# A change to a kernel

A Trainium2 kernel in raw Bass. Each change is traced through the code before it is run; then its result is given, and at the end why.

## The inputs

From the reference program:

~~~python
kernel_name = 'mk_cond_resid_d4_seqx_r4_e90b1c'
~~~

The reference program's inputs, by name, type and shape:

~~~text
x: float32 [128, 64, 1024]
itok_B_8_3872: int32 [128]
itok_B_0_15: int32 [128]
itok_B_6_15: int32 [128]
itok_B_0_2: int32 [128]
L0_cond_log_dt: float32 [64]
L0_cond_C: float32 [64, 64, 2]
L0_cond_log_A_real: float32 [64, 64]
L0_cond_A_imag: float32 [64, 64]
L0_cond_D: float32 [64]
L1_cond_weights: float32 [16, 64, 64]
L2_cond_base_weight: float32 [1024, 1024]
L2_cond_base_bias: float32 [1024]
L2_cond_lora_A_w: float32 [32, 16, 1024]
L2_cond_lora_B_w: float32 [32, 1024, 16]
L3_cond_W: float32 [1024, 1024]
L3_cond_lora_A: float32 [5, 1024, 32]
L3_cond_lora_B_w: float32 [1024, 32]
~~~

## The kernel

This version passes the check below. Parts that the changes do not touch are left out, as marked.

~~~python
import math
import concourse.bass as bass
from concourse import mybir
F32, F32R = mybir.dt.float32, mybir.dt.float32r
I32, U8 = mybir.dt.int32, mybir.dt.uint8
ALU = mybir.AluOpType
ACT = mybir.ActivationFunctionType
B, C, T = 128, 64, 1024
N = 64
P = 128
K8 = T // P
S1 = 16
A2N, R2 = 32, 16
L3N, R3 = 5, 32
AR, LR = A2N * R2, L3N * R3
G = 32
HB = T // 2
TILES = B // 2
KR = 2 * R2 + 2 * R3
# ... lines 20 to 22 left out
TWO_PI = 6.283184
LOG2E = 1.4426950408889634
LN2_HI, LN2_LO = 0.693145751953125, 1.4286068203094172e-06
QT = T // 4
# ... lines 27 to 38 left out
def program(nc, x, steps, cond, adapter, labeler, log_dt, ssm_c, log_a_real, a_imag, ssm_d,
            mix_w, w2, bias2, lora2_a, lora2_b, w3, lora3_a, lora3_b, out):
    base = (nc.sbuf_base + 63) // 64 * 64
    def at(name, shape, dtype, offset):
        size = math.prod(shape[1:]) * mybir.dt.size(dtype)
        assert base + offset + size <= LAYOUT_END, (name, base + offset + size)
        return nc.alloc_sbuf_tensor_at(name, shape, dtype, offset=base + offset), (offset + size + 31) // 32 * 32
    def f(ap):
        return ap.bitcast(F32)
# ... lines 48 to 61 left out
            raws.append(at(f"raw{start}_{i}", [P, HB], F32, o_w[i] + 4 * start)[0])
    ident, o = at("ident", [P, P], F32, o_fixed)
# ... lines 64 to 69 stand in the diff
    staged, o = [], o_st
    for i in range(2):
        t, o = at(f"staged{i}", [P, 2, K8, P], F32R, o)
# ... lines 73 to 79 stand in the diff
    phase, o = at("phase", [P, 6], F32, o)
# ... lines 81 to 87 stand in the diff
        t, o = at(name, [parts, cols], dtype, o)
        return t
    logs, exps = nat("logs", N + 1), nat("exps", N + 1)
    e_k, e_f, e_q, e_2k = (nat(f"e_{n}", N + 1) for n in "kfqs")
    e_i = nat("e_i", N + 1, I32)
# ... lines 93 to 113 stand in the diff
        p2[i], o = at(f"p2_{i}", [P, K8, P], F32, o)
    b2raw, o_b2 = at("b2raw", [P, K8, 3 * P], F32, o)
    b2_out, o = at("b2_out", [P, 2, T], F32R, o_b2)
# ... lines 117 to 123 stand in the diff
    fac_w, o_fac_t = at("fac_w", [P, C, G], F32, o_fac_w)
# ... lines 125 to 132 stand in the diff
        p2_late.append(t)
    assert o <= o_fac_t
    toep_raw, xt, ut, dt, toep, utf, tri = [], [], [], [], [], [], []
    o = o_rest
# ... lines 137 to 143 stand in the diff
                ("ut", ut, [P, 2, K8, P], F32R), ("dt", dt, [P, 2, 2, P], F32R), ("utf", utf, [P, 3, P], F32),
# ... lines 145 to 182 left out
    kern_d = nc.dram_tensor("kern_d", [C, T + P], F32).ap()
    x1_d = nc.dram_tensor("x1_d", [B, C, T], F32).ap()
    b2_d = nc.dram_tensor("b2_d", [A2N, R2, 2, T], F32).ap()
# ... lines 186 to 197 stand in the diff
    STAGED = [("d0", p2[0]), ("d4", p2[4])] + [(f"b2_{m}", b2raw[:, :, m * P:(m + 1) * P]) for m in range(3)] + [
        ("d1", p2[1]), ("d5", p2[5]), ("d2", p2[2]), ("d6", p2[6]), ("d3", p2_late[0]), ("d7", p2_late[1]), ("b2_3", b2raw3)]
    def target(name):
        return ps[ORDER[J[name]][1]]
    def done(name):
# ... lines 203 to 213 stand in the diff
    consts = sem("consts")
    chain = sem("chain")
    pchain = sem("pchain")
    base_ready = sem("base_ready")
    trig_in, trig_out = sem("trig_in"), sem("trig_out")
    part_ready = sem("part_ready")
    fac_sum, fac_mid = sem("fac_sum"), sem("fac_mid")
    fac_turns, fac_decay = sem("fac_turns"), sem("fac_decay")
# ... lines 222 to 236 stand in the diff
            eng.wait_ge(semaphore, value)
# ... lines 238 to 251 left out
    with nc.Block() as block:
        @block.sync
        def _(sp):
# ... lines 255 to 285 stand in the diff
            sp.wait_ge(job_free, freed("c"))
            sp.dma_start(c_d[0:AR].rearrange("(m p) n -> p m n", p=P), c_out[:]).then_inc(c_stored, 16)
            sp.dma_start(c_d[AR:AR + 1], c_row[:]).then_inc(c_stored, 16)
            sp.wait_ge(split_const, 4)
            sp.dma_start(row_d.unsqueeze(0), f(b2_out[0:1])).then_inc(const_stored, 16)
            sp.dma_start(b3_d, f(b2_out[B3_ROWS])).then_inc(const_stored, 16)
            sp.wait_ge(kern_ready, 1)
            sp.dma_start(kern_d[:, 0:T].rearrange("h (q r) -> q h r", q=G), kern[:]).then_inc(kern_stored, 16)
# ... lines 294 to 301 stand in the diff
                sp.dma_start(xt[u][:], x[:, bass.ds(4 * k + u, 1), :].squeeze(1)).then_inc(x_in[u], 16)
# ... lines 303 to 338 left out
                sp.wait_ge(x1_stored[u], 16 * GROUPS)
# ... lines 340 to 346 stand in the diff
            made = [0]
            def const(ins):
                made[0] += 1
                ins.then_inc(consts, 1)
                pool.wait_ge(consts, made[0])
# ... lines 352 to 372 stand in the diff
                ins.then_inc(pchain, 1)
                pool.wait_ge(pchain, steps_done[0])
            tt = nc.gpsimd.tensor_tensor
# ... lines 376 to 416 stand in the diff
                stage_low(n)
# ... lines 418 to 445 left out
            for half in range(2):
                rows = slice(C * half, C * half + C)
                link(tt(mix[rows], mix[rows], ident[rows, C * half:C * half + C].unsqueeze(1).to_broadcast([C, S1, C]), ALU.add))
        @block.scalar
        def _(act):
            copy = nc.scalar.activation
            def trig(to, scale, bias):
# ... lines 453 to 469 stand in the diff
                    act.wait_ge(job_done, done(STAGED[n - 2][0]))
                copy(staged[n % 2][:, 0], of[:], ACT.Copy).then_inc(staged_hi, 1)
            def lower_high(i):
                act.wait_ge(job_done, done(f"d{i}"))
                copy(quadrant(i, 0, M1), target(f"d{i}")[:, 0:HB], ACT.Copy).then_inc(d_hi, 1)
            def upper_high(i):
                t = target(f"d{i + 4}")
                act.wait_ge(job_done, done(f"d{i + 4}"))
                copy(quadrant(i, 0, M2), t[:, 0:HB], ACT.Copy).then_inc(d_hi, 1)
                act.wait_ge(d_raw, 4 * i + 3)
                copy(plain(i, 0, M3), t[:, HB:T], ACT.Copy).then_inc(d_hi, 1)
                copy(quadrant(i, 0, M5), raw_m5[i][:], ACT.Copy).then_inc(d_hi, 1)
                copy(plain(i, 0, M6), raw_m6[i][:], ACT.Copy).then_inc(d_hi, 1)
                copy(plain(i, 0, M7), raw_m7[i][:], ACT.Copy).then_inc(d_hi, 1)
                act.wait_ge(d_raw, 4 * i + 4)
                copy(quadrant(i, 0, M4), raw_m4[i][:], ACT.Copy).then_inc(d_hi, 1)
# ... lines 486 to 528 stand in the diff
            stage_high(8)
# ... lines 530 to 536 stand in the diff
            stage_high(10)
            act.wait_ge(staged_lo, 11)
            act.wait_ge(kern_stored, 32)
# ... lines 540 to 565 left out
        def _(dve):
            count = [0]
            def link(ins):
                count[0] += 1
                ins.then_inc(chain, 1)
# ... lines 571 to 578 stand in the diff
                link(ts(k, k, 127.0, None, ALU.min))
                link(stt(r, k, -LN2_HI, z, ALU.mult, ALU.add))
# ... lines 581 to 584 left out
                link(ts(ki, k, 127.0, None, ALU.add))
# ... lines 586 to 591 stand in the diff
            link(ts(decay[:], ar, step_time, -1.0, ALU.mult, ALU.mult))
            link(ts(angle[:], aim[:], step_time, None, ALU.mult))
            link(ts(turns[:], angle[:], 1.0 / (2 * math.pi), None, ALU.mult))
# ... lines 595 to 618 stand in the diff
            link(nc.vector.reciprocal(den[:], den[:]))
# ... lines 620 to 641 left out
            link(tt(both(3), twice(tmp), twice(tmp2), ALU.add))
# ... lines 643 to 662 stand in the diff
            def lower_low(i):
                t = target(f"d{i}")
                dve.wait_ge(job_done, done(f"d{i}"))
                nc.vector.tensor_copy(raw_m7[i][:], t[:, HB:T]).then_inc(d_raw, 1)
                dve.wait_ge(d_hi, 7 * i + 1)
                tt(quadrant(i, 1, M1), t[:, 0:HB], f(quadrant(i, 0, M1)), ALU.subtract)
                dve.wait_ge(d_raw, 4 * i + 1)
                tt(raw_m5[i][:], raw_m7[i][:], t[:, 0:HB], ALU.subtract).then_inc(job_free, 1)
            def upper_low(i):
                t = target(f"d{i + 4}")
                dve.wait_ge(job_done, done(f"d{i + 4}"))
                dve.wait_ge(job_free, freed(f"d{i}"))
                tt(raw_m6[i][:], t[:, HB:T], raw_m5[i][:], ALU.subtract).then_inc(d_raw, 1)
                tt(raw_m7[i][:], t[:, HB:T], raw_m7[i][:], ALU.subtract).then_inc(d_raw, 1)
                dve.wait_ge(d_raw, 4 * i + 3)
                dve.wait_ge(d_hi, 7 * i + 2)
                tt(raw_m4[i][:], t[:, 0:HB], raw_m6[i][:], ALU.subtract).then_inc(d_raw, 1)
                tt(quadrant(i, 1, M2), t[:, 0:HB], f(quadrant(i, 0, M2)), ALU.subtract)
                dve.wait_ge(d_hi, 7 * i + 3)
                tt(plain(i, 1, M3), t[:, HB:T], f(plain(i, 0, M3)), ALU.subtract).then_inc(job_free, 1)
# ... lines 683 to 691 left out
            def b2_low(m, to):
# ... lines 693 to 702 stand in the diff
            dve.wait_ge(job_done, done("a3a"))
            for h in range(2):
                nc.vector.tensor_copy(lora3_out[:, :, 3 * h:3 * h + 3, :].rearrange("p l c r -> p c l r"),
                                      target("a3a")[:, h * HB:h * HB + 3 * LR].rearrange("p (c l r) -> p c l r", c=3, l=L3N)
                                      ).then_inc(chain if h == 0 else job_free, 1)
            count[0] += 1
# ... lines 709 to 714 stand in the diff
            dve.wait_ge(fac_mid, 1)
# ... lines 716 to 719 left out
            dve.wait_ge(fac_turns, 2)
# ... lines 721 to 727 left out
            dve.wait_ge(job_done, done("c"))
            link(nc.vector.tensor_copy(c_out[:, 0:3], t[:, 0:3 * LR].rearrange("p (m n) -> p m n", m=3)))
            link(nc.vector.tensor_copy(c_out[:, 3], t[:, HB:HB + LR]))
# ... lines 731 to 745 stand in the diff
                                      target(f"k{i}")[0:G, :].rearrange("q (h r) -> q h r", r=G)).then_inc(job_free, 1)
# ... lines 747 to 765 stand in the diff
            dve.wait_ge(staged_lo, 11)
            dve.wait_ge(kern_stored, 32)
# ... lines 768 to 770 left out
            def transposed_low(k, u):
# ... lines 772 to 778 left out
                tt(udiff[:], ps[0][:, 0:QT].rearrange("p (i b) -> p i b", i=2), utf[u % 2][:, 0:2], ALU.subtract).then_inc(diff_ready, 1)
                dve.wait_ge(dt_hi, h + 1)
                tt(dt[u % 2][:, 1], udiff[:], f(dt[u % 2][:, 0]), ALU.subtract).then_inc(dt_lo, 1)
            def masked(k, u):
                h = 4 * k + u
                y, shared = ps[2 + u % 2], ps[1][:, (u % 2) * HB:(u % 2) * HB + QT]
# ... lines 785 to 791 stand in the diff
                tt(y[:, HB + QT:T], y[:, HB + QT:T], shared_in[:], ALU.subtract).then_inc(unfold_done, 1)
                dve.wait_ge(unfold_done, h + 1)
                dve.sem_inc(mask_begun, 1)
                nc.vector.copy_predicated(xt[u][:, HB:T], mask[:, HB:T], y[:, HB:T]).then_inc(x1_ready, 1)
# ... lines 796 to 809 left out
        def _(pe):
            mm = nc.tensor.matmul
            PASSES = ((0, 0), (0, 1), (1, 0))
            def job(name):
                j, to = J[name], ORDER[J[name]][1]
                users = [n for n, t in ORDER[:j] if t == to]
                if users and users[-1] == "par":
                    pe.wait_ge(part_ready, 1)
                elif users:
                    pe.wait_ge(job_free, freed(users[-1]))
                return ps[to]
# ... lines 821 to 825 left out
            def split_job(name, between=None):
                n = stages.index(name)
                t = job(name)
                pe.wait_ge(staged_lo, n + 1)
                for half in range(2):
                    cols = slice(half * HB, (half + 1) * HB)
                    for c in range(K8):
                        for a, b in PASSES:
                            ins = mm(t[:, cols], staged[n % 2][:, a, c, :], p3[:, c, b, cols],
                                     start=c == a == b == 0, stop=c == K8 - 1 and a == 1)
                    if half == 0 and between is not None:
                        between()
                ins.then_inc(job_done, 1)
            def chunk_of(t, n, c):
                for half in range(2):
                    cols = slice(half * HB, (half + 1) * HB)
                    for a, b in PASSES:
# ... lines 843 to 873 stand in the diff
                    n = i - first
# ... lines 875 to 884 stand in the diff
                            lambda c: a3raw[:, c, :])
# ... lines 886 to 899 stand in the diff
                for h in range(C // 2):
# ... lines 901 to 915 stand in the diff
                pe.wait_ge(x_in[u], 16 * k + 16)
# ... lines 917 to 921 left out
            def convolve(k, u):
# ... lines 923 to 941 left out
                for i in range(half_t):
                    to = HB if i >= 2 else HB + QT
# ... lines 944 to 994 left out
        sem(n) for n in ("h_part", "hrow_ready", "turned", "hc_ready", "adapted", "hs_hi", "hs_lo"))
# ... lines 996 to 1006 left out
    def h_table(half, m):
        start = (half * 4 + m) * WIDE + H_AT[m]
        cols = weights[:, :, start:start + KR]
# ... lines 1010 to 1025 left out
    with nc.Block() as block:
        @block.sync
        def _(sp):
            def load_x1(n, v):
                sp.dma_start(x1_in[v][:], x1_rows[bass.ds(2 * n + v, 1)].squeeze(0)).then_inc(x1_landed[v], 16)
            def load_c(v, a, l):
                for b in range(2):
                    rows = slice(b * (R2 + R3), b * (R2 + R3) + R2)
                    cols = bass.ds(l[b] * R3, R3)
                    sp.dma_start(c_gath[v][rows, H3], c_adapters[bass.ds(a[b], 1), :, cols].squeeze(0)).then_inc(c_landed[v], 16)
                    sp.dma_start(c_gath[v][KS + b:KS + b + 1, H3], c_d[AR:AR + 1, cols]).then_inc(c_landed[v], 16)
            def load_stack(v, a):
                for b in range(2):
                    row = b * (R2 + R3)
# ... lines 1040 to 1263 left out
        def _(pe):
            mm = nc.tensor.matmul
            PASSES = ((0, 0), (0, 1), (1, 0))
            QUARTERS = ((0, 0), (1, 0), (1, 1), (0, 1))
            def quarter(n, q):
                v, half = QUARTERS[q]
# ... lines 1270 to 1277 left out
            def turn(n, v):
# ... lines 1279 to 1285 left out
            def product(operand, m, shared, own, chunks, is_wide):
                for i in chunks:
                    for a, b in PASSES:
                        first, end = i == a == b == 0, i == K4 - 1 and a == 1
# ... lines 1290 to 1361 left out
            over_pairs(pe, pair)
# ... lines 1363 to 1376 stand in the diff
    program(nc, *args)
    r = run_bass_kernel_spmd(nc, [arrays], core_ids=[0])
    return r.results[0]["out_0"]
~~~

## The check

Each version is built for the chip and then run in the instruction-level simulator with its race detector on. The run must end, and the outputs must be finite and agree with the reference within bounds. A version can fail by a data race, a semaphore race, a deadlock, NaN or inf, wrong values, a read of memory that it has not written, or a refusal by the build. The simulator fills memory that was never written with NaN and refuses most reads of bytes that still belong to an earlier tile.

## Change 1, to the kernel above

~~~diff
--- before.py
+++ after.py
@@ -64,6 +64,7 @@
     index, o = at("index", [1, 3 * B], I32, o)
     mix, o_mask = at("mix", [P, S1, C], F32, o)
     b3t, _ = at("b3t", [P, T], F32, o)
+    waste = b3t
     mask, o_x = at("mask", [P, T], U8, o_mask)
     B3_ROWS = slice(2 * R2, KS)
     p3, o_st = at("p3", [P, K8, 2, T], F32R, o_x)
@@ -73,7 +74,6 @@
         staged.append(t)
     o_rest = o
     a3raw, o = at("a3raw", [P, K8, LR], F32, o)
-    b3_raw, o = at("b3_raw", [P, K8, R3], F32, o)
     b2raw3, o = at("b2raw3", [P, K8, P], F32, o)
     part, o = at("part", [P, 4, C], F32, o)
     grid, o = at("grid", [P, 2, G], F32, o)
@@ -81,7 +81,7 @@
     last, o = at("last", [G, 1], F32, o)
     dcol, o = at("dcol", [G, C], F32, o)
     bias_col, o = at("bias_col", [P, K8], F32, o)
-    bias_p3, o = at("bias_p3", [P, K8], F32, o)
+    ones, o = at("ones", [P, 1], F32, o)
     o = o_w[0]
     def nat(name, cols, dtype=F32, parts=C):
         nonlocal o
@@ -93,21 +93,20 @@
     aim, cri = nat("aim", N), nat("cri", 2 * N)
     decay, angle, em1, turns, frac, sin1, sinh, cosm1, zr, zi, den, nr, ni, tmp, tmp2 = (
         nat(f"n_{n}", N) for n in range(15))
-    par = nat("par", 4 * 2 * N)
     lens_i, lens = nat("lens_i", 1, I32, P), nat("lens", 1, parts=P)
-    bias8 = nat("bias8", P, parts=K8)
     zero = nat("zero", P)
     ramp = nat("ramp", T, parts=P)
-    waste = nat("waste", T, parts=P)
     assert o <= o_w[1]
     p2, o = [None] * K8, o_w[1]
     for i in (1, 5):
         p2[i], o = at(f"p2_{i}", [P, K8, P], F32, o)
-    lora_a_raw, o_c = at("lora_a_raw", [P, AR // P, T], F32, o)
+    o_c = o
     for i in (0, 4, 3, 7):
         p2[i], o = at(f"p2_{i}", [P, K8, P], F32, o)
+    b3_in, o = at("b3_in", [P, T], F32, o)
     c_out, o = at("c_out", [P, AR // P, LR], F32, o_c)
     c_row, o = at("c_row", [1, LR], F32, o)
+    par, o = at("par", [C, 4 * 2 * N], F32, o_c + 4 * (4 * K8 * P + T))
     assert o <= o_w[2]
     o = o_w[2]
     for i in (2, 6):
@@ -117,7 +116,7 @@
     lora3_out, _ = at("lora3_out", [P, L3N, K8, R3], F32, o_b2)
     o_late = o_w[4 - 1] + 4 * BLOCK - 4 * K8 * T
     assert o <= o_late
-    w3_raw, o = at("w3_raw", [P, K8, T], F32, o_late)
+    p3_raw, o = at("p3_raw", [P, K8, T], F32, o_late)
     assert o == o_fixed
     fac_u, o_fac_v = at("fac_u", [P, C, G], F32, o_late)
     fac_v, o_fac_w = at("fac_v", [P, C, G], F32, o_fac_v)
@@ -125,8 +124,6 @@
     fac_t, o = at("fac_t", [P, C, G], F32, o_fac_t)
     kern, _ = at("kern", [G, C, G], F32, o_fac_t)
     assert o <= o_fixed
-    lora2_out, o = at("lora2_out", [P, A2N, K8, R2], F32, o_late)
-    assert o <= o_fac_w
     p2_late, o = [], o_fac_w
     for i in (3, 7):
         t, o = at(f"p2_late{i}", [P, K8, P], F32, o)
@@ -137,7 +134,7 @@
     for name, to, shape, dtype in (("toep_raw0", toep_raw, [P, TOEP + TFOLD], F32), ("xt0", xt, [P, T], F32)):
         t, o = at(name, shape, dtype, o)
         to.append(t)
-    assert o <= o_rest + 4 * (K8 * LR + K8 * R3 + K8 * P)
+    assert o <= o_rest + 4 * (K8 * LR + K8 * P) + 4 * 4 * C
     o = o_x
     for i in range(2):
         for name, to, shape, dtype in (
@@ -186,12 +183,12 @@
     c_d = nc.dram_tensor("c_d", [AR + 1, LR], F32).ap()
     b3_d = nc.dram_tensor("b3_d", [R3, 2, T], F32).ap()
     row_d = nc.dram_tensor("row_d", [2, T], F32).ap()
-    a2_d = nc.dram_tensor("a2_d", [A2N, P, K8 * R2], F32).ap()
+    a2_d = lora2_a
     a3_d = nc.dram_tensor("a3_d", [L3N, P, K8 * R3], F32).ap()
-    ORDER = [(f"t{i}", 1 + i % 3) for i in range(K8)] + [
-        ("d0", 0), ("par", 1), ("d4", 3), ("a3a", 2), ("a3b", 1), ("b2_0", 0), ("b2_1", 3), ("b2_2", 2),
-        ("c", 1), ("row", 0), ("b3", 3), ("k0", 2), ("k1", 1), ("la0", 0), ("la1", 3), ("la2", 2), ("la3", 1),
-        ("d1", 0), ("d5", 3), ("d2", 2), ("d6", 0), ("d3", 1), ("d7", 2), ("b2_3", 3)]
+    ORDER = [
+        ("d0", 0), ("d4", 3), ("a3a", 2), ("a3b", 1), ("par", 0), ("b2_0", 3), ("b2_1", 2), ("b2_2", 1),
+        ("c", 0), ("row", 3), ("d1", 2), ("d5", 1), ("k0", 0), ("k1", 3),
+        ("d2", 2), ("d6", 0), ("d3", 1), ("d7", 2), ("b2_3", 3)]
     J = {name: j for j, (name, _) in enumerate(ORDER)}
     JOBS = len(ORDER)
     BLOCKS = (0, 4, 1, 5, 2, 6, 3, 7)
@@ -203,11 +200,11 @@
         return J[name] + 1
     def freed(name):
         return J[name] + 1 if J[name] < J["par"] else J[name]
-    SMALL, LATER = 3, 8
-    CONSTS = 7 + 12 + 1
+    SMALL, LATER = 3, 7
+    CONSTS = 7 + 1 + 12 + 1
     sem = nc.alloc_semaphore
-    in_small, in_later, in_la, in_b2, in_b2_3, in_a3, in_b3, in_mix = (
-        sem(f"in_{n}") for n in ("small", "later", "la", "b2", "b2_3", "a3", "b3", "mix"))
+    in_small, in_later, in_b2, in_b2_3, in_a3, in_b3, in_mix = (
+        sem(f"in_{n}") for n in ("small", "later", "b2", "b2_3", "a3", "b3", "mix"))
     in_w3 = [sem(f"in_w3_{i}") for i in range(K8)]
     in_w2 = [sem(f"in_w2_{i}") for i in range(K8)]
     in_late = [sem(f"in_late{i}") for i in range(2)]
@@ -222,15 +219,17 @@
     fac_arg, fac_sin, fac_exp = sem("fac_arg"), sem("fac_sin"), sem("fac_exp")
     factors = sem("factors")
     w3_ready, p2_ready = sem("w3_ready"), sem("p2_ready")
-    job_done, job_hi = sem("job_done"), sem("job_hi")
+    job_done = sem("job_done")
+    p3_hi, p3_lo = sem("p3_hi"), sem("p3_lo")
     job_free = sem("job_free")
     d_hi, d_raw = sem("d_hi"), sem("d_raw")
     staged_hi, staged_lo = sem("staged_hi"), sem("staged_lo")
     kern_ready, kern_stored = sem("kern_ready"), sem("kern_stored")
+    nat_done, biased = sem("nat_done"), sem("biased")
     split_const, const_stored = sem("split_const"), sem("const_stored")
     bias_ready = sem("bias_ready")
     b2_hi, b2_stored = sem("b2_hi"), sem("b2_stored")
-    c_stored, a2_stored, a3_stored = sem("c_stored"), sem("a2_stored"), sem("a3_stored")
+    c_stored, a3_stored = sem("c_stored"), sem("a3_stored")
     p3_part = sem("p3_part")
     def ready(eng, semaphore, value):
         if not isinstance(value, int) or value > 0:
@@ -255,31 +254,22 @@
             for to, of in ((logs[:, 0:N], log_a_real), (logs[:, N:N + 1], log_dt.unsqueeze(1)), (aim[:], a_imag)):
                 sp.dma_start(to, of).then_inc(in_small, 16)
             def load_p2(to, i, landed):
-                cols = slice(i * P, (i + 1) * P)
-                sp.dma_start(to[:], w2.rearrange("(c p) t -> p c t", p=P)[:, :, cols]).then_inc(landed, 16)
-            for i in range(K8):
-                cols = slice(i * P, (i + 1) * P)
-                sp.dma_start(w3_raw[:, :, cols], w3.rearrange("(c p) d -> p c d", p=P)[:, :, cols]).then_inc(in_w3[i], 16)
-                if i == 1:
-                    load_p2(p2[0], 0, in_w2[0])
-                    sp.wait_ge(consts, 7)
-                    sp.dma_start(kern_d[:, T:T + P], zero[:]).then_inc(kern_stored, 16)
-            for i in BLOCKS[1:]:
+                sp.dma_start(to[:], w2[i].rearrange("p (c t) -> p c t", c=K8)).then_inc(landed, 16)
+            load_p2(p2[0], 0, in_w2[0])
+            for c in range(K8):
+                sp.dma_start(p3_raw[:, c], w3[:, c * T:(c + 1) * T]).then_inc(in_w3[c], 16)
+            load_p2(p2[4], 4, in_w2[4])
+            sp.dma_start(a3raw[:], lora3_a.rearrange("p (c n) -> p c n", c=K8)).then_inc(in_a3, 16)
+            for i in BLOCKS[2:]:
                 load_p2(p2[i], i, in_w2[i])
-            for c in range(K8):
-                sp.dma_start(a3raw[:, c, :].rearrange("p (l r) -> p l r", r=R3),
-                             lora3_a.rearrange("l (c p) r -> c p l r", p=P)[c]).then_inc(in_a3, 16)
-            b2_in = lora2_b.rearrange("a (c p) r -> c p a r", p=P)
-            split = 3 * P // R2
-            for c in range(K8):
-                sp.dma_start(b2raw[:, c, :].rearrange("p (a r) -> p a r", r=R2), b2_in[c, :, 0:split]).then_inc(in_b2, 16)
-            for c in range(K8):
-                sp.dma_start(b2raw3[:, c, :].rearrange("p (a r) -> p a r", r=R2), b2_in[c, :, split:A2N]).then_inc(in_b2_3, 16)
-            sp.dma_start(b3_raw[:], lora3_b.rearrange("(c p) r -> p c r", p=P)).then_inc(in_b3, 16)
+            split = K8 * 3 * P
+            sp.dma_start(b2raw[:], lora2_b[:, 0:split].rearrange("p (c n) -> p c n", c=K8)).then_inc(in_b2, 16)
+            sp.dma_start(b2raw3[:], lora2_b[:, split:].rearrange("p (c n) -> p c n", c=K8)).then_inc(in_b2_3, 16)
+            sp.dma_start(b3_in[B3_ROWS], lora3_b).then_inc(in_b3, 16)
+            sp.wait_ge(consts, CONSTS)
+            sp.dma_start(kern_d[:, T:T + P], zero[:]).then_inc(kern_stored, 16)
             sp.wait_ge(job_free, freed("a3b"))
             sp.dma_start(a3_d.rearrange("l p n -> p l n"), lora3_out[:].rearrange("p l c r -> p l (c r)")).then_inc(a3_stored, 16)
-            sp.wait_ge(job_done, done("a3b"))
-            sp.dma_start(lora_a_raw[:], lora2_a.rearrange("(c a) r t -> (a r) c t", c=AR // P)).then_inc(in_la, 16)
             for m in range(3):
                 sp.wait_ge(job_free, freed(f"b2_{m}"))
                 sp.dma_start(b2_rows[m * P:(m + 1) * P], f(b2_out[:])).then_inc(b2_stored, 16)
@@ -294,8 +284,6 @@
             sp.wait_ge(job_done, done("k1"))
             for v in range(2):
                 load_p2(p2_late[v], (3, 7)[v], in_late[v])
-            sp.wait_ge(job_free, freed("la3"))
-            sp.dma_start(a2_d.rearrange("a p n -> p a n"), lora2_out[:].rearrange("p a c r -> p a (c r)")).then_inc(a2_stored, 16)
             def load_x(k, u):
                 if not isinstance(k, int) or k > 0:
                     sp.wait_ge(x1_stored[u], 16 * k)
@@ -340,7 +328,6 @@
             sp.wait_ge(b2_stored, 16 * (AR // P))
             sp.wait_ge(c_stored, 32)
             sp.wait_ge(const_stored, 32)
-            sp.wait_ge(a2_stored, 16)
             sp.wait_ge(a3_stored, 16)
         @block.gpsimd
         def _(pool):
@@ -352,21 +339,23 @@
             const(nc.gpsimd.memset(ident[:], 0.0))
             const(nc.gpsimd.affine_select(ident[:], ident[:], pattern=[[-1, P]], base=0, channel_multiplier=1,
                                           compare_op=ALU.not_equal, fill=1.0))
-            const(nc.gpsimd.iota(grid[:, 0, :], pattern=[[-G, G]], base=G * (G - 1), channel_multiplier=0,
-                                 allow_small_or_imprecise_dtypes=True))
-            const(nc.gpsimd.iota(grid[:, 1, :], pattern=[[-1, G]], base=G - 1, channel_multiplier=0,
-                                 allow_small_or_imprecise_dtypes=True))
-            const(nc.gpsimd.memset(last[:], 0.0))
-            const(nc.gpsimd.affine_select(last[:], last[:], pattern=[[0, 1]], base=1 - G, channel_multiplier=1,
-                                          compare_op=ALU.not_equal, fill=1.0))
-            const(nc.gpsimd.memset(zero[:], 0.0))
-            for half, turns3 in enumerate(((0.25, 0.5, 0.25), (0.5, 0.75, 0.0))):
-                for j, turn in enumerate(turns3):
-                    const(nc.gpsimd.memset(phase[64 * half:64 * half + 64, j:j + 1], turn))
-                    const(nc.gpsimd.memset(phase[64 * half:64 * half + 64, 3 + j:4 + j], turn * TWO_PI))
-            const(nc.gpsimd.iota(ramp[:], pattern=[[1, T]], base=0, channel_multiplier=0,
-                                 allow_small_or_imprecise_dtypes=True))
-            assert made[0] == CONSTS
+            def later_consts():
+                const(nc.gpsimd.iota(grid[:, 0, :], pattern=[[-G, G]], base=G * (G - 1), channel_multiplier=0,
+                                     allow_small_or_imprecise_dtypes=True))
+                const(nc.gpsimd.iota(grid[:, 1, :], pattern=[[-1, G]], base=G - 1, channel_multiplier=0,
+                                     allow_small_or_imprecise_dtypes=True))
+                const(nc.gpsimd.memset(last[:], 0.0))
+                const(nc.gpsimd.affine_select(last[:], last[:], pattern=[[0, 1]], base=1 - G, channel_multiplier=1,
+                                              compare_op=ALU.not_equal, fill=1.0))
+                const(nc.gpsimd.memset(zero[:], 0.0))
+                const(nc.gpsimd.memset(ones[:], 1.0))
+                for half, turns3 in enumerate(((0.25, 0.5, 0.25), (0.5, 0.75, 0.0))):
+                    for j, turn in enumerate(turns3):
+                        const(nc.gpsimd.memset(phase[64 * half:64 * half + 64, j:j + 1], turn))
+                        const(nc.gpsimd.memset(phase[64 * half:64 * half + 64, 3 + j:4 + j], turn * TWO_PI))
+                const(nc.gpsimd.iota(ramp[:], pattern=[[1, T]], base=0, channel_multiplier=0,
+                                     allow_small_or_imprecise_dtypes=True))
+                assert made[0] == CONSTS
             steps_done = [0]
             def link(ins):
                 steps_done[0] += 1
@@ -376,41 +365,49 @@
             def stage_low(n):
                 pool.wait_ge(staged_hi, n + 1)
                 tt(staged[n % 2][:, 1], STAGED[n][1][:], f(staged[n % 2][:, 0]), ALU.subtract).then_inc(staged_lo, 1)
-            def w3_identity(i):
+            def p3_identity(i):
                 pool.wait_ge(in_w3[i], 16)
-                block_of = w3_raw[:, i, i * P:(i + 1) * P]
+                block_of = p3_raw[:, i, i * P:(i + 1) * P]
                 tt(block_of, block_of, ident[:], ALU.add).then_inc(w3_ready, 1)
             def p2_identity(to, i, landed):
                 pool.wait_ge(landed, 16)
                 tt(to[:, i, :], to[:, i, :], ident[:], ALU.add).then_inc(p2_ready, 1)
-            for i in range(K8):
-                w3_identity(i)
-                if i == 1:
-                    p2_identity(p2[0], 0, in_w2[0])
-                if i == 2:
-                    stage_low(0)
-            for i in BLOCKS[1:]:
+            p2_identity(p2[0], 0, in_w2[0])
+            p3_identity(0)
+            stage_low(0)
+            for i in range(1, K8):
+                p3_identity(i)
+            p2_identity(p2[4], 4, in_w2[4])
+            later_consts()
+            stage_low(1)
+            for i in BLOCKS[2:]:
                 p2_identity(p2[i], i, in_w2[i])
-                if i == 1:
-                    stage_low(1)
             def across(j):
                 return part[:, j, :].unsqueeze(2).to_broadcast([P, C, G])
             def steps_of(j):
                 return grid[:, j, :].unsqueeze(1).to_broadcast([P, C, G])
+            pool.wait_ge(biased, 2)
+            link(tt(waste[:], p3_raw[:, 0, :], p3_raw[:, 1, :], ALU.add))
+            for c in range(2, K8):
+                pool.wait_ge(biased, c + 1)
+                ins = tt(waste[:], waste[:], p3_raw[:, c, :], ALU.add)
+                if c < K8 - 1:
+                    link(ins)
+            ins.then_inc(bias_ready, 1)
+            stage_low(2)
+            stage_low(3)
             pool.wait_ge(part_ready, 1)
+            pool.wait_ge(p3_lo, K8)
             pool.wait_ge(bias_ready, 1)
-            pool.wait_ge(job_done, done("t7"))
             tt(fac_v[:], across(1), steps_of(0), ALU.mult).then_inc(fac_turns, 1)
             tt(fac_t[:], across(0), steps_of(0), ALU.mult).then_inc(fac_decay, 1)
-            stage_low(2)
             pool.wait_ge(fac_exp, 1)
             pool.wait_ge(fac_sin, 1)
             link(tt(fac_u[:], fac_u[:], fac_t[:], ALU.mult))
+            stage_low(4)
             tt(fac_u[:], fac_u[:], across(2), ALU.mult).then_inc(fac_sum, 1)
-            stage_low(3)
             pool.wait_ge(fac_arg, 2)
             tt(fac_v[:], across(1), steps_of(1), ALU.mult).then_inc(fac_turns, 1)
-            stage_low(4)
             pool.wait_ge(fac_mid, 1)
             tt(fac_t[:], across(0), steps_of(1), ALU.mult).then_inc(fac_decay, 1)
             for n in range(5, len(STAGED)):
@@ -453,17 +450,16 @@
                 nc.scalar.activation(to, to, ACT.Sin, scale=scale, bias=bias).then_inc(fac_sin, 1)
             for to, of in ((cri[:], ssm_c.rearrange("h n c -> h (n c)")), (lens_i[:], steps.unsqueeze(1)),
                            (dcol[:], ssm_d.unsqueeze(0).to_broadcast([G, C])),
-                           (bias8[:], bias2.rearrange("(c p) -> c p", p=P)),
+                           (bias_col[:], bias2),
                            (index[:, 0:B], cond.unsqueeze(0)), (index[:, B:2 * B], adapter.unsqueeze(0)),
-                           (index[:, 2 * B:3 * B], labeler.unsqueeze(0)),
-                           (b3t[:], bias2.unsqueeze(0).to_broadcast([P, T]))):
+                           (index[:, 2 * B:3 * B], labeler.unsqueeze(0))):
                 act.dma_start(to, of).then_inc(in_later, 16)
             def stage_high(n):
                 name, of = STAGED[n]
                 if name == "b2_3":
-                    act.wait_ge(in_b2_3, 16 * K8)
+                    act.wait_ge(in_b2_3, 16)
                 elif name[0] == "b":
-                    act.wait_ge(in_b2, 16 * K8)
+                    act.wait_ge(in_b2, 16)
                 else:
                     act.wait_ge(p2_ready, (1, 2, 0, 0, 0, 3, 4, 5, 6, 9, 10)[n])
                 if n >= 2:
@@ -486,43 +482,46 @@
             def b2_high(m, to):
                 act.wait_ge(job_done, done(f"b2_{m}"))
                 copy(to[:, 0], target(f"b2_{m}"), ACT.Copy).then_inc(b2_hi, 1)
+            stage_high(0)
             for i in range(K8):
-                act.wait_ge(job_done, done(f"t{i}"))
-                copy(p3[:, i, 0, :], target(f"t{i}"), ACT.Copy).then_inc(job_hi, 1)
-                if i == 0:
-                    act.wait_ge(trig_in, 1)
-                    nc.scalar.activation(sin1[:], frac[:], ACT.Sin, scale=TWO_PI).then_inc(trig_out, 1)
-                    nc.scalar.activation(sinh[:], frac[:], ACT.Sin, scale=TWO_PI / 2).then_inc(trig_out, 1)
-                if i == 1:
-                    stage_high(0)
+                act.wait_ge(w3_ready, i + 1)
+                copy(p3[:, i, 0, :], p3_raw[:, i, :], ACT.Copy).then_inc(p3_hi, 1)
             stage_high(1)
+            act.wait_ge(trig_in, 1)
+            nc.scalar.activation(sin1[:], frac[:], ACT.Sin, scale=TWO_PI).then_inc(trig_out, 1)
+            nc.scalar.activation(sinh[:], frac[:], ACT.Sin, scale=TWO_PI / 2).then_inc(trig_out, 1)
+            act.wait_ge(in_later, 16 * LATER)
+            for i in range(K8):
+                act.wait_ge(p3_lo, i + 1)
+                nc.scalar.activation(p3_raw[:, i, :], p3_raw[:, i, :], ACT.Identity, scale=bias_col[:, i:i + 1]).then_inc(biased, 1)
             act.wait_ge(kern_stored, 16)
-            act.wait_ge(part_ready, 1)
-            act.wait_ge(bias_ready, 1)
+            act.wait_ge(nat_done, 1)
             lower_high(0)
+            upper_high(0)
+            stage_high(2)
+            stage_high(3)
             act.wait_ge(fac_decay, 1)
             nc.scalar.activation(fac_t[:], fac_t[:], ACT.Exp).then_inc(fac_exp, 1)
             act.wait_ge(fac_arg, 1)
             trig(fac_u[:], -TWO_PI, phase[:, 3:4])
-            stage_high(2)
             act.wait_ge(fac_arg, 2)
             trig(fac_w[:], -TWO_PI, phase[:, 4:5])
-            upper_high(0)
-            stage_high(3)
             act.wait_ge(a3_stored, 16)
             b2_high(0, b2_out)
             stage_high(4)
+            act.wait_ge(b2_stored, 16)
+            b2_high(1, b2_out)
+            stage_high(5)
             act.wait_ge(fac_decay, 2)
             nc.scalar.activation(fac_t[:], fac_t[:], ACT.Exp).then_inc(fac_exp, 1)
             act.wait_ge(fac_arg, 3)
             trig(fac_w[:], -TWO_PI, phase[:, 5:6])
-            for m in (1, 2):
-                act.wait_ge(job_done, done(f"b2_{m}"))
-                act.wait_ge(b2_stored, 16 * m)
-                b2_high(m, b2_out)
-                stage_high(m + 4)
+            act.wait_ge(b2_stored, 32)
+            b2_high(2, b2_out)
+            stage_high(6)
             act.wait_ge(staged_lo, 7)
             act.wait_ge(c_stored, 32)
+            act.wait_ge(split_const, 4)
             lower_high(1)
             stage_high(7)
             upper_high(1)
@@ -530,7 +529,6 @@
             act.wait_ge(staged_lo, 9)
             act.wait_ge(b2_stored, 48)
             act.wait_ge(const_stored, 32)
-            act.wait_ge(a2_stored, 16)
             lower_high(2)
             stage_high(9)
             upper_high(2)
@@ -571,8 +569,8 @@
                 dve.wait_ge(chain, count[0])
             tt, ts, stt = nc.vector.tensor_tensor, nc.vector.tensor_scalar, nc.vector.scalar_tensor_tensor
             def p3_low(i):
-                dve.wait_ge(job_hi, i + 1)
-                tt(p3[:, i, 1, :], target(f"t{i}"), f(p3[:, i, 0, :]), ALU.subtract).then_inc(job_free, 1)
+                dve.wait_ge(p3_hi, i + 1)
+                tt(p3[:, i, 1, :], p3_raw[:, i, :], f(p3[:, i, 0, :]), ALU.subtract).then_inc(p3_lo, 1)
             def exp_parts(z, k, r, q, two_k, ki):
                 link(ts(k, z, LOG2E, ROUND, ALU.mult, ALU.add))
                 link(ts(k, k, ROUND, -126.0, ALU.subtract, ALU.max))
@@ -586,6 +584,8 @@
                 link(ts(two_k.bitcast(I32), ki, 23, None, ALU.logical_shift_left))
             dve.wait_ge(in_small, 16 * SMALL)
             exp_parts(logs[:], e_k[:], e_f[:], e_q[:], e_2k[:], e_i[:])
+            for i in range(K8):
+                p3_low(i)
             link(tt(e_q[:], e_q[:], e_2k[:], ALU.mult))
             link(tt(exps[:], e_q[:], e_2k[:], ALU.add))
             ar, step_time = exps[:, 0:N], exps[:, N:N + 1]
@@ -595,24 +595,16 @@
             link(ts(tmp[:], turns[:], ROUND, ROUND, ALU.add, ALU.subtract))
             dve.wait_ge(chain, count[0])
             tt(frac[:], turns[:], tmp[:], ALU.subtract).then_inc(trig_in, 1)
-            p3_low(0)
-            p3_low(1)
             exp_parts(decay[:], e_k[:, 0:N], e_f[:, 0:N], e_q[:, 0:N], e_2k[:, 0:N], e_i[:, 0:N])
             link(tt(e_q[:, 0:N], e_q[:, 0:N], e_2k[:, 0:N], ALU.mult))
             link(ts(e_f[:, 0:N], e_2k[:, 0:N], 1.0, None, ALU.subtract))
             link(tt(em1[:], e_q[:, 0:N], e_f[:, 0:N], ALU.add))
-            p3_low(2)
-            p3_low(3)
-            p3_low(4)
             dve.wait_ge(trig_out, 2)
             link(tt(tmp[:], sinh[:], sinh[:], ALU.mult))
             link(ts(cosm1[:], tmp[:], -2.0, None, ALU.mult))
             link(stt(zr[:], cosm1[:], 1.0, em1[:], ALU.add, ALU.mult))
             link(tt(zr[:], zr[:], cosm1[:], ALU.add))
             link(stt(zi[:], em1[:], 1.0, sin1[:], ALU.add, ALU.mult))
-            p3_low(5)
-            p3_low(6)
-            p3_low(7)
             link(tt(tmp[:], ar, ar, ALU.mult))
             link(tt(den[:], aim[:], aim[:], ALU.mult))
             link(tt(den[:], den[:], tmp[:], ALU.add))
@@ -643,20 +635,7 @@
             nc.vector.tensor_copy(lens[:], lens_i[:]).then_inc(base_ready, 1)
             dve.wait_ge(base_ready, 1)
             dve.wait_ge(consts, CONSTS)
-            link(ts(mask[:], ramp[:], lens[:], None, ALU.is_lt))
-            mask_made = count[0]
-            def bias_products(first, end):
-                for c in range(first, end):
-                    link(nc.vector.tensor_tensor_reduce(out=waste[:], in0=w3_raw[:, c, :], in1=b3t[:], scale=1.0, scalar=0.0,
-                                                        op0=ALU.mult, op1=ALU.add, accum_out=bias_p3[:, c:c + 1]))
-            dve.wait_ge(w3_ready, K8)
-            bias_products(0, 2)
-            dve.wait_ge(job_done, done("par"))
-            t = target("par")
-            link(nc.vector.tensor_copy(part[:], t[:, 0:4 * C].rearrange("p (j h) -> p j h", j=4)))
-            nc.vector.tensor_copy(bias_col[:], t[:, 4 * C:4 * C + K8]).then_inc(part_ready, 1)
-            bias_products(2, K8)
-            nc.vector.memset(waste[:, 0:1], 0.0).then_inc(bias_ready, 1)
+            ts(mask[:], ramp[:], lens[:], None, ALU.is_lt).then_inc(nat_done, 1)
             def reduced(to, of, j):
                 link(ts(to, of, phase[:, j:j + 1], ROUND, ALU.add, ALU.add))
                 stt(to, to, ROUND, of, ALU.subtract, ALU.subtract).then_inc(fac_arg, 1)
@@ -693,10 +672,8 @@
                 dve.wait_ge(b2_hi, m + 1)
                 tt(to[:, 1], target(f"b2_{m}"), f(to[:, 0]), ALU.subtract).then_inc(job_free, 1)
             dve.wait_ge(kern_stored, 16)
+            dve.wait_ge(nat_done, 1)
             lower_low(0)
-            dve.wait_ge(fac_turns, 1)
-            reduced(fac_u[:], fac_v[:], 0)
-            reduced(fac_w[:], fac_v[:], 1)
             upper_low(0)
             def across(j):
                 return part[:, j, :].unsqueeze(2).to_broadcast([P, C, G])
@@ -709,6 +686,12 @@
             dve.wait_ge(job_done, done("a3b"))
             nc.vector.tensor_copy(lora3_out[:, :, 6:8, :].rearrange("p l c r -> p c l r"),
                                   target("a3b")[:, 0:2 * LR].rearrange("p (c l r) -> p c l r", c=2, l=L3N)).then_inc(job_free, 1)
+            dve.wait_ge(job_done, done("par"))
+            nc.vector.tensor_copy(part[:], target("par")[:, 0:4 * C].rearrange("p (j h) -> p j h", j=4)).then_inc(part_ready, 1)
+            dve.wait_ge(part_ready, 1)
+            dve.wait_ge(fac_turns, 1)
+            reduced(fac_u[:], fac_v[:], 0)
+            reduced(fac_w[:], fac_v[:], 1)
             dve.wait_ge(fac_exp, 1)
             dve.wait_ge(fac_sin, 2)
             tt(fac_w[:], fac_w[:], fac_t[:], ALU.mult).then_inc(fac_mid, 1)
@@ -731,15 +714,20 @@
             nc.vector.tensor_copy(c_row[:], t[0:1, HB + LR:HB + 2 * LR]).then_inc(job_free, 1)
             dve.wait_ge(job_done, done("row"))
             nc.vector.tensor_copy(b3t[0:1], target("row")[0:1, :]).then_inc(job_free, 1)
-            dve.wait_ge(job_done, done("b3"))
-            ts(b3t[B3_ROWS], target("b3")[0:R3, :], 0.5, None, ALU.mult).then_inc(job_free, 1)
-            dve.wait_ge(job_free, freed("b3"))
+            dve.wait_ge(in_b3, 16)
+            link(ts(b3_in[B3_ROWS], b3_in[B3_ROWS], 0.5, None, ALU.mult))
+            dve.wait_ge(job_free, freed("row"))
             dve.wait_ge(b2_stored, 48)
-            for rows in (slice(0, 1), B3_ROWS):
-                nc.vector.tensor_copy(b2_out[rows, 0], b3t[rows]).then_inc(split_const, 1)
+            for rows, of in ((slice(0, 1), b3t), (B3_ROWS, b3_in)):
+                nc.vector.tensor_copy(b2_out[rows, 0], of[rows]).then_inc(split_const, 1)
             dve.wait_ge(split_const, 2)
-            for rows in (slice(0, 1), B3_ROWS):
-                tt(b2_out[rows, 1], b3t[rows], f(b2_out[rows, 0]), ALU.subtract).then_inc(split_const, 1)
+            for rows, of in ((slice(0, 1), b3t), (B3_ROWS, b3_in)):
+                tt(b2_out[rows, 1], of[rows], f(b2_out[rows, 0]), ALU.subtract).then_inc(split_const, 1)
+            dve.wait_ge(split_const, 4)
+            dve.wait_ge(staged_lo, 7)
+            dve.wait_ge(c_stored, 32)
+            lower_low(1)
+            upper_low(1)
             for i in range(2):
                 dve.wait_ge(job_done, done(f"k{i}"))
                 nc.vector.tensor_copy(kern[:, i * C // 2:(i + 1) * C // 2, :],
@@ -747,19 +735,10 @@
             dve.wait_ge(job_free, freed("k1"))
             link(ts(dcol[:], dcol[:], 1.0, last[:], ALU.add, ALU.mult))
             tt(kern[:, :, G - 1], kern[:, :, G - 1], dcol[:], ALU.add).then_inc(kern_ready, 1)
-            for i in range(4):
-                dve.wait_ge(job_done, done(f"la{i}"))
-                nc.vector.tensor_copy(lora2_out[:, :, 2 * i:2 * i + 2, :].rearrange("p a c r -> p c a r"),
-                                      target(f"la{i}").rearrange("p (c a r) -> p c a r", c=2, a=A2N)).then_inc(job_free, 1)
-            dve.wait_ge(staged_lo, 7)
-            dve.wait_ge(c_stored, 32)
-            lower_low(1)
-            upper_low(1)
             sums_low(0)
             sums_low(1)
             dve.wait_ge(staged_lo, 9)
             dve.wait_ge(const_stored, 32)
-            dve.wait_ge(a2_stored, 16)
             lower_low(2)
             upper_low(2)
             sums_low(2)
@@ -785,7 +764,7 @@
                 dve.wait_ge(conv_done, h + 1)
                 ready(dve, unfold_done, h)
                 nc.vector.tensor_copy(shared_in[:], shared).then_inc(shared_out, 1)
-                dve.wait_ge(chain, mask_made)
+                dve.wait_ge(nat_done, 1)
                 nc.vector.copy_predicated(xt[u][:, 0:HB], mask[:, 0:HB], y[:, 0:HB])
                 dve.wait_ge(shared_out, h + 1)
                 tt(y[:, HB:HB + QT], y[:, HB:HB + QT], shared_in[:], ALU.add)
@@ -843,31 +822,20 @@
                         ins = mm(t[:, cols], staged[n % 2][:, a, c, :], p3[:, c, b, cols],
                                  start=c == a == b == 0, stop=c == K8 - 1 and a == 1)
                 return ins
-            def transpose_w3(i):
-                t = job(f"t{i}")
-                pe.wait_ge(w3_ready, i + 1)
-                for c in range(K8):
-                    ins = nc.tensor.transpose(t[:, c * P:(c + 1) * P], w3_raw[:, c, i * P:(i + 1) * P], ident[:])
-                ins.then_inc(job_done, 1)
-            for i in range(3):
-                transpose_w3(i)
             for c in range(K8):
-                if c + 3 < K8:
-                    transpose_w3(c + 3)
-                pe.wait_ge(job_free, freed(f"t{c}"))
+                pe.wait_ge(p3_lo, c + 1)
                 pe.wait_ge(staged_lo, 1)
-                ins = chunk_of(target("d0"), 0, c)
+                ins = chunk_of(job("d0"), 0, c)
             ins.then_inc(job_done, 1)
             def parameters():
                 t = job("par")
                 pe.wait_ge(base_ready, 1)
-                pe.wait_ge(in_later, 16 * LATER)
                 for q in range(4):
-                    nc.tensor.transpose(t[:, q * C:(q + 1) * C], par[:, q * 2 * N:(q + 1) * 2 * N], ident[0:C, 0:C])
-                nc.tensor.transpose(t[:, 4 * C:4 * C + K8], bias8[:], ident[0:K8, 0:K8]).then_inc(job_done, 1)
-            split_job("d4", between=parameters)
+                    ins = nc.tensor.transpose(t[:, q * C:(q + 1) * C], par[:, q * 2 * N:(q + 1) * 2 * N], ident[0:C, 0:C])
+                ins.then_inc(job_done, 1)
+            split_job("d4")
             pe.wait_ge(p2_ready, K8)
-            pe.wait_ge(in_a3, 16 * K8)
+            pe.wait_ge(in_a3, 16)
             for name, first, end in (("a3a", 0, 6), ("a3b", 6, 8)):
                 t = job(name)
                 for i in range(first, end):
@@ -875,10 +843,12 @@
                     start = n // 3 * HB + n % 3 * LR
                     ins = over_chunks(t[:, start:start + LR], lambda c: p2[i][:, c, :], lambda c: a3raw[:, c, :])
                 ins.then_inc(job_done, 1)
+            parameters()
             for m in range(3):
                 split_job(f"b2_{m}")
             t = job("c")
-            pe.wait_ge(in_b2_3, 16 * K8)
+            pe.wait_ge(in_later, 16 * LATER)
+            pe.wait_ge(in_b2_3, 16)
             for m in range(4):
                 start = m // 3 * HB + m % 3 * LR
                 over_chunks(t[:, start:start + LR], lambda c: b2raw3[:, c, :] if m == 3 else b2raw[:, c, m * P:(m + 1) * P],
@@ -886,14 +856,12 @@
             over_chunks(t[0:1, HB + LR:HB + 2 * LR], lambda c: bias_col[:, c:c + 1], lambda c: a3raw[:, c, :]).then_inc(job_done, 1)
             t = job("row")
             pe.wait_ge(bias_ready, 1)
-            for c in range(K8):
-                ins = mm(t[0:1, c * P:(c + 1) * P], bias_p3[:, c:c + 1], ident[:], start=True, stop=True)
+            for half in range(2):
+                cols = slice(half * HB, (half + 1) * HB)
+                ins = mm(t[0:1, cols], ones[:], waste[:, cols], start=True, stop=True)
             ins.then_inc(job_done, 1)
-            t = job("b3")
-            pe.wait_ge(in_b3, 16)
-            for c in range(K8):
-                ins = nc.tensor.transpose(t[0:R3, c * P:(c + 1) * P], b3_raw[:, c, :], ident[:])
-            ins.then_inc(job_done, 1)
+            for name in ("d1", "d5"):
+                split_job(name)
             pe.wait_ge(factors, 1)
             for q in range(2):
                 t = job(f"k{q}")
@@ -901,15 +869,7 @@
                     c = q * C // 2 + h
                     ins = mm(t[0:G, h * G:(h + 1) * G], fac_u[:, c, :], fac_v[:, c, :], start=True, stop=True)
                 ins.then_inc(job_done, 1)
-            pe.wait_ge(in_la, 16)
-            for q in range(4):
-                t = job(f"la{q}")
-                for i in range(2 * q, 2 * q + 2):
-                    for c in range(AR // P):
-                        to = i % 2 * HB + c * P
-                        ins = nc.tensor.transpose(t[:, to:to + P], lora_a_raw[:, c, i * P:(i + 1) * P], ident[:])
-                ins.then_inc(job_done, 1)
-            for name in ("d1", "d5", "d2", "d6", "d3", "d7"):
+            for name in ("d2", "d6", "d3", "d7"):
                 split_job(name)
             def transpose_x(k, u):
                 h = 4 * k + u
@@ -1363,14 +1323,26 @@
 _INS = ["x", "itok_B_8_3872", "itok_B_0_15", "itok_B_6_15", "itok_B_0_2", "L0_cond_log_dt", "L0_cond_C",
         "L0_cond_log_A_real", "L0_cond_A_imag", "L0_cond_D", "L1_cond_weights", "L2_cond_base_weight",
         "L2_cond_base_bias", "L2_cond_lora_A_w", "L2_cond_lora_B_w", "L3_cond_W", "L3_cond_lora_A", "L3_cond_lora_B_w"]
+def _packed(np, a, split):
+    return np.concatenate([a[:, :, :split].reshape(len(a), -1), a[:, :, split:].reshape(len(a), -1)], axis=1)
 def kernel(**inputs):
     import numpy as np
     from concourse import bacc
     from concourse.bass_utils import run_bass_kernel_spmd
     nc = bacc.Bacc("TRN2", target_bir_lowering=False, num_devices=1, dynamic_dma_scratch_size=1024)
+    layouts = {
+        "L2_cond_base_weight": lambda w: w.reshape(8, 128, 8, 128).transpose(2, 1, 0, 3).reshape(8, 128, 1024),
+        "L2_cond_base_bias": lambda b: b.reshape(8, 128).T,
+        "L2_cond_lora_A_w": lambda a: a.reshape(32, 16, 8, 128).transpose(0, 3, 2, 1).reshape(32, 128, 128),
+        "L2_cond_lora_B_w": lambda b: _packed(np, b.reshape(32, 8, 128, 16).transpose(2, 1, 0, 3).reshape(128, 8, 512), 384),
+        "L3_cond_W": lambda w: w.reshape(1024, 8, 128).transpose(2, 1, 0).reshape(128, 8192),
+        "L3_cond_lora_A": lambda a: a.reshape(5, 8, 128, 32).transpose(2, 1, 0, 3).reshape(128, 1280),
+        "L3_cond_lora_B_w": lambda b: b.T,
+    }
     arrays, args = {}, []
     for name in _INS:
-        a = np.ascontiguousarray(inputs[name])
+        a = np.asarray(inputs[name])
+        a = np.ascontiguousarray(layouts[name](a) if name in layouts else a)
         arrays[f"in_{name}"] = a
         args.append(nc.dram_tensor(f"in_{name}", a.shape, mybir.dt.from_np(a.dtype), kind="ExternalInput").ap())
     args.append(nc.dram_tensor("out_0", (B, C, T), F32, kind="ExternalOutput").ap())
~~~

### Trace

1. The hunks in order:
 - `waste = b3t`.
 - `b3_raw` and `bias_p3` go; `ones` arrives.
 - `par` leaves the `nat` area for block 1, beside the new `b3_in`; `lora_a_raw` and `lora2_out` go.
 - `w3_raw` becomes `p3_raw`.
 - The `xt0` overlay bound changes.
 - `a2_d` becomes the input.
 - `ORDER` loses t, b3 and la and gets new PSUM pairs; LATER is 7, CONSTS 21.
 - Semaphores: `p3_hi`, `p3_lo`, `nat_done` and `biased` come; `job_hi`, `in_la` and `a2_stored` go.
 - The SP loads become packed.
 - Pool, ACT, DVE and PE are reordered.
 - The host packs the weights.

2. Layouts. `L3_cond_W` becomes [p, c, row] = W[row, 128c+p], which is what the removed transposes put into `p3[:, c]`. The identity goes to `p3_raw[:, i, i*P:(i+1)*P]`, the diagonal. `w2[i]` is [p, (c t)]; lora A of L3 is [p, (c l r)]; lora B of L2 holds 8*384 = 3072 columns and then 1024, and `split = K8 * 3 * P` is 3072. `lora2_a` is [a, p, (c r)], the old `a2_d` form. `b.T` is [32, 1024], as the transpose gave. All agree.

3. Space. Block 1 holds 2*4096 + 4*4096 + 4096 (`b3_in`) + 2048 (`par`) = 30720 bytes. The definition of `o_w` is left out. If its step is 4*BLOCK, block 2's 8192+12288+8192 = 28672 under `assert o <= o_late`, with `o_late` 32768 bytes before the end of block 3, forces twice the step to be at least 61440. The step is then at least 30720, so block 1 fits. The `o_rest` group shrinks. The overlay bound is 5120+4096+1024 = 10240, the same as before.

4. PSUM pairs and `job_free`. DVE increments in the order d0, d4, a3a, a3b, then (par excluded) b2_0..2, c, row, d1, d5, k0, k1. `freed("d0")` is 1, a3b 4, b2_0 5, c 8, row 9, d1 10, k1 13. Users per pair: 0 = d0, par, c, k0, d6; 1 = a3b, b2_2, d5, d3; 2 = a3a, b2_1, d1, d2, d7; 3 = d4, b2_0, row, k1, b2_3. c follows par and takes `part_ready`. DVE does d1/d5 before k0/k1, matching `ORDER`. The counts match.

5. First stretch, traced for a cycle. Pool: `p2_identity(p2[0])`, `p3_identity(0)`, `stage_low(0)`, the other seven. ACT: `stage_high(0)` at `p2_ready` 1, then eight copies, each at `w3_ready` i+1. DVE: `p3_low(i)` at `p3_hi` i+1. PE runs d0 chunk c at `p3_lo` c+1. ACT's `stage_high(1)` needs `p2_ready` 2, which Pool gives before `later_consts`. Then come the trig pair and eight `biased`, each after `p3_lo` i+1, so the in-place scaling follows the DVE read. Before d0's result is read, ACT and DVE wait for `kern_stored` 16, which SP issues after `consts` 21 (7+1+12+1), and for `nat_done`, which DVE gives after the same constants. No wait points backwards.

6. Does the bias row hold? `bias_col[p, c]` is bias[128c+p], loaded within the seven `in_later` transfers. Pool adds c = 0, 1 at `biased` 2, c = 2 at 3, and c = 7 at 8; each sum is linked before the next. `ones` sums the partitions, fp32 against fp32, 512 columns per matmul, within one bank. This equals (W+I)·bias. `ones` is written before `bias_ready`, which PE waits for.

7. `waste` shares bytes with `mix`: `b3t` is placed at the `o` where `mix` starts. The wait of the mix load is left out. The PE read of `waste` precedes `done("row")`, then the DVE row copy, then `split_const`; a load ordered behind the old constant split is ordered behind this read too.

8. Pool overwrites `p3_raw` with `fac_v` and `fac_t`. It waits for `p3_lo` 8 and `bias_ready`, itself behind `biased` 8. DVE's `fac_u`/`fac_w` writes follow `fac_turns` 1. All p3_raw readers are finished.

9. Block reuse. Block 0: `nat_done` comes last on DVE, and the `zero` DMA is covered by `kern_stored`; `par` no longer lies there. Block 1: `lower_high(1)` and `lower_low(1)` wait for `staged_lo` 7, `c_stored` 32 and `split_const` 4. The first covers p2 for d0, d4, d1 and d5, the second job c and so par and the a3 jobs, the third `b3_in`. Is dropping `a2_stored` at block 2 safe, where `fac_u` may begin up to 2048 bytes below block 3? The d2 writers wait for `done("d2")` = 15, and PE issues k1 (14) earlier; the Trainium skill states that MATMULs complete in program order. Closed. `part`, perhaps under `xt0` now, is last read for `factors`, ahead of k1, on which SP waits.

10. Middle stretch. Pool `stage_low(2)` needs ACT past `upper_high(0)`, which needs d4 (`staged_lo` 2) and DVE's `upper_low(0)`: both are available. DVE then does a3a, a3b and par; PE runs par with d0 freed. ACT's `fac_decay` 1 follows `part_ready`. `stage_low(4)` needs `stage_high(4)`, which needs job b2_0 done at `staged_lo` 3. That is in place.

11. ACT now does `b2_high(1)` behind `b2_stored` 16 before its second `fac_exp`. That needs DVE's `b2_low(0)`, whose place in lines 716 to 727 is left out. If it stood after DVE's wait for the second exponential, there would be a cycle; if before `fac_turns` 2, none. The old ACT order set `b2_high(0)` apart and did 1 and 2 in a later loop, which fits the early placement, but the text does not show it.

12. Late stretch. d1 needs `staged_lo` 6 and d5 needs 7; neither reads the kernel factors. DVE reaches k0 after `upper_low(1)`, which needs ACT's `upper_high(1)` behind `stage_high(7)`, behind d1. SP loads `p2_late` after k1. The Pool lines that take the late blocks are left out; placed right after `stage_low(6)` they close, since k1 needs only `staged_lo` 7. For `masked`, `nat_done` replaces the chain count on the same mask.

13. Semaphores. `p3_hi`, `p3_lo`, `biased` and `nat_done` each have one incrementing engine. `in_w3[c]` and the single `in_a3`, `in_b2` and `in_b3` transfers are each waited for at their full 16. No ambiguous wait appears.

14. Nothing printed fails. The riskiest new access is Pool's overwrite of `p3_raw` with the factors, closed by `pool.wait_ge(bias_ready, 1)` with `pool.wait_ge(p3_lo, K8)`. The residual risk is the unseen DVE order in step 11, which would show as a hang. The forecast is a pass.

Verdict before the run: it passes the check (chance of passing: 69 in 100).

### Result

The version passed the check. It also gave the right result on a Trainium2 chip.

## Why change 1 passed

A near version failed with a data race:

~~~text
RaceCondition: Single-core race (core 0)
WRITE(raw6912_1_57) without proper synchronization with prior op READ(b3_in_117) which is DVE instruction #109, but this WRITE is only synchronized with DVE instructions through #107.
Prior Instruction I-1144 : DVE TensorTensor out=[dt.float32r@b2_out_124_set+66560:[[2048, 32], [1, 1024]]] in=[dt.float32@b3_in_117_set+32768:[[1024, 32], [1, 1024]], dt.float32@b2_out_124_set+65536:[[2048, 32], [1, 1024]]] op=AluOpType.subtract  update:S[split_const]++1
Current Instruction I-1148 : DVE TensorCopy wait:S[job_done]>=11 out=[dt.float32@raw6912_1_57_set:[[512, 128], [1, 512]]] in=[dt.float32@ps_set+2560:[[4096, 128], [1, 512]]]  update:S[d_raw]++1
~~~

From that version to this one:

~~~diff
--- before.py
+++ after.py
@@ -724,4 +724,5 @@
             for rows, of in ((slice(0, 1), b3t), (B3_ROWS, b3_in)):
                 tt(b2_out[rows, 1], of[rows], f(b2_out[rows, 0]), ALU.subtract).then_inc(split_const, 1)
+            dve.wait_ge(split_const, 4)
             dve.wait_ge(staged_lo, 7)
             dve.wait_ge(c_stored, 32)
~~~

The place that could break most easily is block 1's reuse. `b3_in` lies 24576 to 28672 bytes past `o_w[1]`, and `raw6912_1` starts at 4*6912 = 27648, inside it, with 2048 bytes. The writer there that the message names is in `lower_low(1)`: `nc.vector.tensor_copy(raw_m7[i][:], t[:, HB:T])`. Its printed wait, `job_done` at `done("d1")` = 11, says only that PE has finished d1; PE does not wait for the DVE split of the bias rows.

In the near version DVE waited for `split_const` 2, then issued the two subtractions, then went on to `lower_low(1)`. The message names exactly that pair: the subtract reading `b3_in` (DVE instruction #109) and the copy into `raw6912_1_57`, ordered only through #107. Here `dve.wait_ge(split_const, 4)` stands between them, and the four increments all come from DVE, so 4 means both subtractions have ended. ACT's own wait for 4 guards ACT's later writes, not this DVE copy.

The deciding rule is the message's: program order alone between two DVE instructions does not count as synchronization. The Trainium skill's language on VectorE is narrower: a drain follows each operation but is not a data-visibility fence, and its measured hazard is read-after-write. Whether this write-after-read would harm a chip without the wait was not run.

The trace in hindsight. The forecast was right. Step 9 decided it: `split_const` 4 before `lower_low(1)` covers `b3_in`, the very wait the near version lacked. The sums recount: 30720 bytes in block 1, 10240 for the overlay bound, `done("d2")` = 15, 21 constants. Steps 4, 11 and 12 leaned on left-out lines: where `b2_low` stands on DVE and where Pool takes the late blocks; step 7 leaned on the unseen wait of the mix load. The passing run settles for the simulator that these neither hang nor race. Step 14 named the `p3_raw` overwrite as riskiest, though the near run points to `b3_in`.

To carry over. When a buffer moves into memory that a later stage overwrites, find its last reader and the first overwriter, and check that a wait or an explicit drain on the overwriter's own engine covers that reader, even when both run on DVE.
